# A change to a kernel

A Trainium2 kernel in raw Bass. Each change is traced through the code before it is run; then its result is given, and at the end why.

## The inputs

From the reference program:

~~~python
kernel_name = 'mk_flamingo_gated_d1_seqx_r4_56dd21'
~~~

The reference program's inputs, by name, type and shape:

~~~text
x: float32 [4, 512, 256]
ctx_768: float32 [4, 1601, 192]
g_xattn: float32 [1]
g_ffn: float32 [1]
L0_xattn_Wq: float32 [256, 256]
L0_xattn_bq: float32 [256]
L0_xattn_Wk: float32 [192, 256]
L0_xattn_bk: float32 [256]
L0_xattn_Wv: float32 [192, 256]
L0_xattn_bv: float32 [256]
L0_xattn_W1: float32 [256, 512]
L0_xattn_b1: float32 [512]
L0_xattn_W2: float32 [512, 256]
L0_xattn_b2: float32 [256]
L0_ffn_Wg_s: float32 [512, 256]
L0_ffn_Wu_s: float32 [512, 256]
L0_ffn_Wd_s: float32 [256, 512]
L0_ffn_Wg: float32 [8, 512, 256]
L0_ffn_Wu: float32 [8, 512, 256]
L0_ffn_Wd: float32 [8, 256, 512]
L0_ffn_Wr: float32 [8, 256]
L0_ffn_rb: float32 [8]
~~~

## The kernel

This version passes the check below. Parts that the changes do not touch are left out, as marked.

~~~python
from contextlib import ExitStack
import numpy as np
import concourse.bass as bass
from concourse import mybir
ALU = mybir.AluOpType
ACT = mybir.ActivationFunctionType
AX = mybir.AxisListType
F32 = mybir.dt.float32
F32R = mybir.dt.float32r
I32 = mybir.dt.int32
U32 = mybir.dt.uint32
P = 128
B, N, D = 4, 512, 256
M, C = 1601, 192
H, HD = 16, 16
F1 = 512
E = 8
DMA_RING = 4096
EPS = 1e-5
SCALE = HD ** -0.5
NT = N // P
# ... lines 22 to 28 stand in the diff
FK = F2 // P
TOP = 2
NBLK = (TOP * B * N - E) // P + E
NXB = 4
EARLY = 9
SLOTS = TOP * B * N
COMBINED = 4
# ... lines 36 to 38 left out
LAST = slice(TT - NT, TT)
# ... lines 40 to 44 left out
NR = 3
# ... lines 46 to 49 left out
ROWS = 64
VW = HD + 1
# ... lines 52 to 58 left out
def ends():
    done = []
    for i in range(TT + NBLK + 2):
        t = tile_of(i - 2) if i >= 2 else None
        if t is not None and t in [c for j in range(i) for c in combines(j)]:
            done.append((t, "y_out", i - 1))
        done += [(t, "combined", t + 1) for t in combines(i) if t < EARLY or t + NBLK + 2 <= i]
    return done
def key_rows(mt):
    return min(P, M - mt * P)
def schedule():
# ... lines 70 to 78 left out
    def v_jobs(b):
        return [("V", b, g) for g in range(VJOBS)]
    chunks = [[] for _ in range(UNITS * MT)]
    ahead = []
    for u in range(1, UNITS):
        start = MT * (u - 1) - LEAD
        for n, chunk in enumerate(scores(u)):
# ... lines 86 to 91 left out
    for u in range(UNITS):
        b, hg = divmod(u, 4)
# ... lines 94 to 98 left out
        if hg == 0 and b > 0:
            for dt in range(2):
                at[4 + dt].append(("OT", b - 1, dt))
            for f, mt in enumerate((7, 8, 9, 11)):
                at[mt].append(("W1", b - 1, f))
            at[12].append(("W2", b - 1, 0))
        if hg == 1 and b > 0:
            at[0].append(("W2", b - 1, 1))
        if hg == 1 and b + 1 < B:
# ... lines 108 to 110 left out
        if hg == 2 and b + 1 < B:
            for mt, job in zip((0, 1, 3, 5, 6, 7, 8, 9, 11, 12), k_jobs(b + 1)[5:] + v_jobs(b + 1)):
                at[mt].append(job)
        if u == UNITS - 1:
            for n in range(B - 1):
# ... lines 116 to 121 left out
    parts = [k[6:7], k[7:8], q[1:2]] + [[("V", 0, g, i)] for g in range(VJOBS) for i in range(min(2, MT - 2 * g))]
    for n, pair in enumerate(scores(0)):
        early.append(pair)
        if n % 2 == 1 or n > 9:
            early += parts.pop(0) if parts else []
    for part in parts:
        early += part
    early += [("MX", 0)] + ahead
    b = B - 1
    last = ([("SUM", UNITS - 1), ("OT", b, 0), ("OT", b, 1)] + [("W1", b, f) for f in range(F1 // P)] +
            [("W2", b, 0), ("W2", b, 1)])
    return first, early, [(m // MT, m % MT, chunks[m], others[m]) for m in range(UNITS * MT)], last
def build(nc, I, O):
    with ExitStack() as whole:
        def kept(name, shape):
            return whole.enter_context(nc.sbuf_tensor(name, shape, F32))
        x1 = kept("x1", [P, TT, D])
        stats, mv = kept("stats", [P, TT, 6]), kept("mv", [P, TT, 2])
        veps, power, rstd = kept("veps", [P, TT]), kept("power", [P, TT]), kept("rstd", [P, TT])
        tg = kept("tg", [P, 2])
        ident = kept("ident", [P, P])
# ... lines 143 to 148 stand in the diff
        wgu_s = cold[:, 0:4 * F2].rearrange("p (k n) -> p k n", k=2)
        wd_s = cold[:, 4 * F2:4 * F2 + FK * D].rearrange("p (k n) -> p k n", k=FK)
# ... lines 151 to 157 stand in the diff
        rows = slice(k * P, (k + 1) * P)
        sp.dma_start(gu[:, k, 0:F2], I["WgT"][e, rows, :]).then_inc(done, 16)
        sp.dma_start(gu[:, k, F2:2 * F2], I["WuT"][e, rows, :]).then_inc(done, 16)
    sp.dma_start(down, I["WdT"][e].rearrange("(k p) n -> p k n", p=P)).then_inc(done, 16)
def rstd_on_pool(nc, pool, tiles, mv, veps, rstd, power, ready, at, done, before):
    n = tiles.stop - tiles.start
    pool.wait_ge(ready, at)
    nc.gpsimd.tensor_scalar(veps[:, tiles], mv[:, tiles, 1], EPS, None, ALU.add).then_inc(done, 1)
# ... lines 166 to 172 stand in the diff
                      if item[0] != "S" and (item[0] != "V" or item[3] == 0)]
    order = before + [job for _, _, _, jobs in steps for job in jobs] + last_jobs
    place = {job: n for n, job in enumerate(order)}
    pairs = [item for item in early if item[0] == "S"] + [pair for _, _, chunk, _ in steps for pair in chunk]
    pair_at = {pair: n for n, pair in enumerate(pairs)}
    ring = list(before)
    for u, mt, _, jobs in steps:
# ... lines 180 to 182 left out
    ring_at = {user: n for n, user in enumerate(ring)}
    def bank(user):
        return ring_at[user] % NR
# ... lines 186 to 188 left out
    by_act = [job for job in order if job[0] in ("XT", "V", "OT", "W1")]
    by_dve = [job for job in order if job[0] not in ("XT", "V", "OT", "W1")]
    leading = [job for job in order if job[0] in ("Q", "K")]
    freed = {job: n + 1 for jobs in (by_act, by_dve) for n, job in enumerate(jobs)}
    hi_count = {job: n + 1 for n, job in enumerate(leading)}
    def count(job):
        return place[job] + 1
    with ExitStack() as ctx:
        def sb(name, shape, dt=F32):
            return ctx.enter_context(nc.sbuf_tensor(name, shape, dt))
        def sem(name):
            return ctx.enter_context(nc.semaphore(name))
        s_ps = ctx.enter_context(nc.psum_tensor("s_ps", [P, NSP, 2, 512], F32))
        ring_ps = ctx.enter_context(nc.psum_tensor("ring_ps", [P, NR, 512], F32))
# ... lines 203 to 215 stand in the diff
        kc = parts[:, 4 * N:4 * (N + MP)].rearrange("p (t c n) -> p t c n", t=2, c=2).bitcast(F32R)
        vp = sb("vp", [P, 2, MT, H, VW])
        kst = [sb(f"kst{i}", [P, 2, MP], F32R) for i in range(NKB)]
        qst = [sb(f"qst{i}", [P, 2, N], F32R) for i in range(NKB)]
        warm = sb("warm", [P, TT])
        mpart = sb("mpart", [P, 2, 2, NT, 4])
# ... lines 222 to 226 left out
        onT = sb("onT", [P, NT, H, HD])
        onc = sb("onc", [P, 2, N])
        h1 = sb("h1", [P, F1 // P, N])
        gb2 = sb("gb2", [P, D])
        x_loaded, w_loaded = [sem(f"x_loaded{b}") for b in range(B)], sem("w_loaded")
        qk_loaded = sem("qk_loaded")
# ... lines 233 to 239 stand in the diff
        hi_ready = sem("hi_ready")
        xn_ready = sem("xn_ready")
        s_full, s_free = sem("s_full"), sem("s_free")
        job_full, free_act, free_dve = sem("job_full"), sem("free_act"), sem("free_dve")
        dve_part = sem("dve_part")
        stack_loaded = [sem(f"stack_loaded{i}") for i in range(NKB)]
        row_loaded = [sem(f"row_loaded{i}") for i in range(NKB)]
        mx_ready = sem("mx_ready")
        st_full, exp_done, pv_done, pv_free = sem("st_full"), sem("exp_done"), sem("pv_done"), sem("pv_free")
        xn2_ready = sem("xn2_ready")
        ws_loaded = sem("ws_loaded")
        stats_ready, stats2_ready = sem("stats_ready"), sem("stats2_ready")
# ... lines 252 to 258 stand in the diff
        block = ctx.enter_context(nc.Block())
        @block.sync
        def _(sp):
            def load_x(b):
# ... lines 263 to 274 stand in the diff
            for dst, r0, r1 in ((c0, 0, P), (c1, P, C)):
# ... lines 276 to 283 stand in the diff
                                 ).then_inc(half_loaded, 16)
                sp.wait_ge(free_dve, freed["Q", 0, 0])
                for c, part in ((0, 0), (1, 0), (2, 1)):
                    sp.dma_start(qst[0][c:P:4].bitcast(F32), qc[0:64, 0, part, :].bitcast(F32)
                                 ).then_inc(half_loaded, 16)
                sp.wait_ge(free_dve, freed["K", 0, 0, 3])
                for c, part in ((0, 0), (1, 1), (2, 0)):
                    sp.dma_start(kst[0][c:P:4, :, rest].bitcast(F32), kc[0:64, 0, part, rest].bitcast(F32)
                                 ).then_inc(stack_loaded[0], 16)
            def load_stacks(u):
                b, hg = divmod(u, 4)
                sp.wait_ge(free_dve, max(freed["K", b, hg // 2, 3], freed["Q", b, hg // 2]))
                if u >= NKB:
                    sp.wait_ge(st_full, 4 * MT * (u - NKB + 1))
                rows, dt = slice(64 * (hg % 2), 64 * (hg % 2) + 64), hg // 2
                for c, k_part, q_part in ((0, 0, 0), (1, 1, 0), (2, 0, 1)):
                    sp.dma_start(kst[u % NKB][c:P:4].bitcast(F32), kc[rows, dt, k_part, :].bitcast(F32)
                                 ).then_inc(stack_loaded[u % NKB], 16)
                    sp.dma_start(qst[u % NKB][c:P:4].bitcast(F32), qc[rows, dt, q_part, :].bitcast(F32)
                                 ).then_inc(stack_loaded[u % NKB], 16)
            def load_rows(u):
                sp.wait_ge(free_dve, freed["MX", u])
                sp.dma_start(qst[u % NKB][ROWS - 1:P:ROWS].rearrange("j p n -> j (p n)").bitcast(F32),
                             mneg[:].bitcast(F32)).then_inc(row_loaded[u % NKB], 16)
            sp.wait_ge(pool_ready, 3)
# ... lines 309 to 313 left out
            for b in range(2, B):
                load_x(b)
            for u in range(UNITS):
                b, hg = divmod(u, 4)
# ... lines 318 to 321 left out
                else:
                    sp.wait_ge(xn2_ready, NT * (B - 1))
                    sp.dma_start(rows_dram[0:LAST.start * P, :].rearrange("(t p) d -> p t d", p=P),
                                 xn2[:, 0:LAST.start, :]).then_inc(rows_stored, 16)
                if hg == 2 and b + 2 < B:
                    load_ctx(b + 2)
                if u == UNITS - 2:
                    sp.wait_ge(job_full, count(("V", B - 1, VJOBS - 1)))
                    load_expert(sp, I, E, wgu_s, wd_s, ws_loaded)
            sp.wait_ge(rows_stored, 16)
            sp.wait_ge(ws_loaded, 80)
        @block.gpsimd
        def _(pool):
            nc.gpsimd.memset(power[:], -0.5)
            nc.gpsimd.memset(ident[:], 0.0).then_inc(pool_ready, 1)
            pool.wait_ge(pool_ready, 1)
            nc.gpsimd.affine_select(out=ident[:], in_=ident[:], compare_op=ALU.not_equal, fill=1.0, base=0,
                                    pattern=[[-1, P]], channel_multiplier=1).then_inc(pool_ready, 1)
# ... lines 340 to 343 left out
            last.then_inc(pool_ready, 1)
            first_at, second_at = (1, 2, 3, 5), (4, 6, 7)
            def make_rstd(b):
                rstd_on_pool(nc, pool, slice(b * NT, (b + 1) * NT), mv, veps, rstd, power, var_ready, first_at[b],
                             rstd_ready, 2 * b)
            def normalise(b):
                pool.wait_ge(rstd_ready, 2 * (b + 1))
                pool.wait_ge(job_full, count(("XT", b - 1, 1)))
                for t in range(NT):
                    i = b * NT + t
                    nc.gpsimd.tensor_scalar(xn[:, t, :], x1[:, i, :], mv[:, i, 0:1], rstd[:, i:i + 1],
                                            ALU.subtract, ALU.mult).then_inc(xn_ready, 1)
            def add_bias(b):
                pool.wait_ge(xn_ready, NT * (b + 1))
                pool.wait_ge(var_ready, first_at[b])
                for i in range(b * NT, (b + 1) * NT):
                    nc.gpsimd.tensor_tensor(x1[:, i, :], x1[:, i, :], gb2[:], ALU.add).then_inc(biased, 1)
            def second_norm(b):
                tiles = range(b * NT, (b + 1) * NT)
                rstd_on_pool(nc, pool, slice(b * NT, (b + 1) * NT), mv, veps, rstd, power, var_ready, second_at[b],
                             rstd_ready, 2 * (B + b))
                pool.wait_ge(rstd_ready, 2 * (B + b + 1))
                for t in tiles:
                    nc.gpsimd.tensor_scalar(xn2[:, t, :], x1[:, t, :], mv[:, t, 0:1], rstd[:, t:t + 1],
                                            ALU.subtract, ALU.mult).then_inc(xn2_ready, 1)
            make_rstd(0)
            pool.wait_ge(tanh_done, 1)
            pool.wait_ge(w_loaded, 16 * W_LOADS)
            nc.gpsimd.tensor_scalar(gb2[:], b2[:], tg[:, 0:1], None, ALU.mult).then_inc(gated, 1)
            pool.wait_ge(gated, 1)
            add_bias(0)
# ... lines 375 to 382 stand in the diff
                    add_bias(b + 2)
                if u == UNITS - 3:
                    for v in range(UNITS - NKB, UNITS):
                        pool.wait_ge(stack_loaded[v % NKB], stacks(v))
                    for done in range(B - 2):
                        second_norm(done)
                if u == UNITS - 2:
                    second_norm(B - 2)
# ... lines 391 to 404 stand in the diff
                             (b2[:], I["b2"].partition_broadcast(P)),
                             (gates[:, 0:1], I["g_xattn"].partition_broadcast(P)),
                             (gates[:, 1:2], I["g_ffn"].partition_broadcast(P)),
                             (wr[:], I["WrT"].rearrange("(k p) e -> p k e", p=P)),
                             (rb[:], I["rb"].partition_broadcast(P))):
                act.dma_start(dst, src).then_inc(w_loaded, 16)
            act.wait_ge(qk_loaded, 16 * QK_LOADS)
            nc.scalar.activation(warm[:], power[:], ACT.Identity)
            def take_pv(u):
                act.wait_ge(pv_done, MT * (u + 1))
                if u > 0:
                    act.wait_ge(job_full, count(("SUM", u - 1)))
                nc.scalar.activation(osb[:], pv_ps[:], ACT.Copy).then_inc(pv_free, 1)
            def take(job):
                kind, b = job[0], job[1]
                slot = ring_ps[:, bank(job)]
                if kind == "Q":
                    dt = job[2]
                    if dt == 0 and b > 0:
                        u = 4 * b - 1
                        act.wait_ge(stack_loaded[u % NKB], stacks(u))
                    act.wait_ge(job_full, count(job))
                    nc.scalar.activation(qc[:, dt, 0, :], slot, ACT.Identity, bias=bq[:, dt:dt + 1]
                                         ).then_inc(hi_ready, 1)
# ... lines 429 to 435 stand in the diff
                        act.wait_ge(job_full, count(("Q", b - 1, 1)))
                    act.wait_ge(job_full, count(job))
                    nc.scalar.activation(xnT[:, job[2], :], slot, ACT.Copy).then_inc(free_act, 1)
                elif kind == "V":
                    _, b, g = job
                    mts = min(2, MT - 2 * g)
                    w = key_rows(2 * g + mts - 1)
                    if b >= 2 and g == 0:
                        act.wait_ge(pv_done, 4 * MT * (b - 1))
                    act.wait_ge(job_full, count(job))
                    nc.scalar.activation(vp[0:w, b % 2, 2 * g:2 * g + mts, :, 0:HD],
                                         slot[0:w, 0:mts * D].rearrange("p (m h d) -> p m h d", h=H, d=HD), ACT.Copy
                                         ).then_inc(free_act, 1)
                elif kind == "OT":
# ... lines 450 to 456 stand in the diff
                        act.wait_ge(job_full, count(("W2", b - 1, 1)))
                    act.wait_ge(job_full, count(job))
                    nc.scalar.activation(h1[:, f, :], slot, ACT.Relu, bias=b1[:, f:f + 1]).then_inc(free_act, 1)
            for job in first:
                take(job)
            for job in before[len(first):]:
                take(job)
            act.wait_ge(w_loaded, 16 * W_LOADS)
            nc.scalar.activation(tg[:], gates[:], ACT.Tanh).then_inc(tanh_done, 1)
            def exp(idx):
# ... lines 467 to 471 left out
                nc.scalar.activation(probs[0:w, m % NPB, h, :], ring_ps[0:w, bank(("st", idx)), :], ACT.Exp,
# ... lines 473 to 489 left out
        def _(pe):
            def free_bank(user):
                if user is None:
                    return
                if user[0] == "st":
                    pe.wait_ge(exp_done, user[1] + 1)
                elif user in by_act:
# ... lines 497 to 514 stand in the diff
                slot = ring_ps[:, bank(job)]
                free_bank(bank_owner(job))
                kind = job[0]
                if kind == "XT":
                    _, b, dt = job
                    pe.wait_ge(xn_ready, NT * (b + 1))
                    for t in range(NT):
                        last = nc.tensor.transpose(slot[:, t * P:(t + 1) * P], xn[:, t, dt * P:(dt + 1) * P], ident[:])
                elif kind == "Q":
                    _, b, dt = job
                    pe.wait_ge(free_act, freed["XT", b, 1])
                    for k in range(2):
                        last = nc.tensor.matmul(slot, wq[:, k, dt * P:(dt + 1) * P], xnT[:, k, :],
                                                start=(k == 0), stop=(k == 1))
                elif kind == "K":
# ... lines 530 to 544 stand in the diff
                elif kind == "SUM":
                    pe.wait_ge(pv_free, job[1] + 2)
                    for t in range(NT):
                        last = nc.tensor.transpose(slot[:, t * P:(t + 1) * P], osb[:, t * P:(t + 1) * P], ident[:])
                elif kind == "OT":
                    _, b, dt = job
                    pe.wait_ge(free_dve, freed["SUM", 4 * b + 3])
                    heads = slice(dt * P // HD, (dt + 1) * P // HD)
                    for t in range(NT):
                        last = nc.tensor.transpose(slot[:, t * P:(t + 1) * P],
                                                   onT[:, t, heads, :].rearrange("p h d -> p (h d)"), ident[:])
                elif kind == "XT2":
                    _, b, k = job
                    pe.wait_ge(xn2_ready, NT * (b + 1))
                    for t in range(NT):
                        last = nc.tensor.transpose(slot[:, t * P:(t + 1) * P],
                                                   xn2[:, b * NT + t, k * P:(k + 1) * P], ident[:])
                elif kind == "LG":
                    b = job[1]
                    pe.wait_ge(free_dve, freed["XT2", b, 1])
                    for t in range(NT):
                        at = (b * NT + t) * P
                        for k in range(2):
                            last = nc.tensor.matmul(slot[:, t * E:(t + 1) * E], xn2T[:, k, at:at + P],
                                                    wr[:, k, :], start=(k == 0), stop=(k == 1))
                elif kind == "W1":
                    _, b, f = job
                    pe.wait_ge(free_act, freed["OT", b, 1])
                    for k in range(2):
                        last = nc.tensor.matmul(slot, w1[:, k, f * P:(f + 1) * P], onc[:, k, :],
                                                start=(k == 0), stop=(k == 1))
                elif kind == "W2":
                    _, b, half = job
                    pe.wait_ge(free_act, freed["W1", b, F1 // P - 1])
                    for i in range(2):
                        t = 2 * half + i
                        for k in range(F1 // P):
                            last = nc.tensor.matmul(slot[:, i * D:(i + 1) * D], h1[:, k, t * P:(t + 1) * P],
                                                    w2[:, k, :], start=(k == 0), stop=(k == F1 // P - 1))
                last.then_inc(job_full, 1)
            def score(pair):
# ... lines 586 to 593 left out
                for i in range(NT) if t == NT else (t,):
                    for j in range(2):
                        rows = slice(64 * j, 64 * j + ROWS - 1)
                        out = (s_ps[:, n % NSP, j, i * STAIL:(i + 1) * STAIL] if t == NT else
                               s_ps[:, n % NSP, j, 0:SFULL])
                        keys = slice(q * SFULL, MP if t == NT else (q + 1) * SFULL)
                        last = nc.tensor.matmul(out, qst[u % NKB][rows, p, i * P:(i + 1) * P],
                                                kst[u % NKB][rows, p, keys], start=True, stop=True)
                        if t < NT or i == NT - 1:
                            last.then_inc(s_full, 1)
            def st(idx):
# ... lines 605 to 610 left out
                rows = slice(64 * (h % 2), 64 * (h % 2) + ROWS)
                nc.tensor.matmul(ring_ps[0:w, bank(("st", idx)), :], kst[u % NKB][rows, h // 2, mt * P:mt * P + w],
                                 qst[u % NKB][rows, h // 2, :], start=True, stop=True).then_inc(st_full, 1)
            def pv(m):
                u, mt = divmod(m, MT)
                b, hg = divmod(u, 4)
                w = key_rows(mt)
                pe.wait_ge(exp_done, 4 * (m + 1))
                if mt == 0:
                    pe.wait_ge(free_act, freed["V", b, VJOBS - 1])
                    pe.wait_ge(pv_free, u + 1)
                values = vp[0:w, b % 2, mt].rearrange("p h o -> p (h o)")
                for h in range(4):
                    c0 = VW * (4 * hg + h)
                    c1 = min(c0 + 32, VW * H)
                    last = nc.tensor.matmul(pv_ps[32 * h:32 * h + c1 - c0, :], values[:, c0:c1],
# ... lines 627 to 633 stand in the diff
                    score(item)
                elif item[0] == "V":
                    half_value(item[2], item[3])
                else:
                    do(item)
            pe.wait_ge(free_dve, freed["MX", 0])
            pe.wait_ge(free_act, freed["V", 0, VJOBS - 1])
# ... lines 641 to 656 left out
            pv(MT * UNITS - 1)
            for job in last_jobs:
                do(job)
        @block.vector
        def _(dve):
            parts = [0]
            def own(ins):
# ... lines 664 to 672 stand in the diff
                for i in range(NT):
                    last = nc.vector.bn_stats(stats[:, i, :], x1[:, i, :])
                own(last)
                for i in range(NT):
                    last = nc.vector.bn_aggr(mv[:, i, :], stats[:, i, :])
                last.then_inc(var_ready, 1)
            def statistics(b, mt):
                if 1 <= mt <= NT:
                    dve.wait_ge(x_loaded[b], 16)
                    i = b * NT + mt - 1
                    nc.vector.bn_stats(stats[:, i, :], x1[:, i, :]).then_inc(stats_ready, 1)
                if mt == NT + 1:
                    dve.wait_ge(stats_ready, NT * b)
                    for t in range(b * NT, (b + 1) * NT):
                        last = nc.vector.bn_aggr(mv[:, t, :], stats[:, t, :])
                    last.then_inc(var_ready, 1)
            first_statistics()
            dve.wait_ge(qk_loaded, 16 * QK_LOADS)
            def normalise():
                dve.wait_ge(rstd_ready, 2)
                for t in range(NT):
                    nc.vector.tensor_scalar(xn[:, t, :], x1[:, t, :], mv[:, t, 0:1], rstd[:, t:t + 1],
                                            ALU.subtract, ALU.mult).then_inc(xn_ready, 1)
            def second_statistics(b, mt):
                i = b * NT + mt - 1
                if 1 <= mt <= NT:
                    dve.wait_ge(free_dve, freed["W2", b, 1])
                    nc.vector.bn_stats(stats[:, i, :], x1[:, i, :]).then_inc(stats2_ready, 1)
                if mt == NT + 1:
                    dve.wait_ge(stats2_ready, NT * (b + 1))
                    for t in range(b * NT, (b + 1) * NT):
                        last = nc.vector.bn_aggr(mv[:, t, :], stats[:, t, :])
                    last.then_inc(var_ready, 1)
            def top_of(pair):
# ... lines 707 to 716 left out
                if (p, t) == (1, NT):
                    dve.wait_ge(s_free, n + 1)
                    if u >= 1:
                        dve.wait_ge(job_full, count(("MX", u - 1)))
                    nc.vector.tensor_reduce(mx[:], mpart[:].rearrange("p j i t q -> p (j i) t q"), AX.X, ALU.max).then_inc(mx_ready, 1)
            def do(job):
                slot = ring_ps[:, bank(job)]
                kind = job[0]
                if kind in ("XT", "V", "OT", "W1"):
                    return
                dve.wait_ge(job_full, count(job))
                if kind == "LG":
                    at = job[1] * NT
                    nc.vector.tensor_tensor(logit[:, at:at + NT], slot[:, 0:NT * E].rearrange("p (t e) -> p t e", e=E),
                                            rb[:, None, :].to_broadcast([P, NT, E]), ALU.add
                                            ).then_inc(free_dve, 1)
                elif kind == "XT2":
                    _, b, k = job
                    nc.vector.tensor_copy(xn2T[:, k, b * N:(b + 1) * N], slot).then_inc(free_dve, 1)
                elif kind == "Q":
                    _, b, dt = job
                    dve.wait_ge(hi_ready, hi_count[job])
                    nc.vector.scalar_tensor_tensor(out=qc[:, dt, 1, :], in0=slot, scalar=bq[:, dt:dt + 1],
                                                   in1=qc[:, dt, 0, :].bitcast(F32), op0=ALU.add, op1=ALU.subtract
# ... lines 741 to 749 stand in the diff
                    u = job[1]
                    if u >= 1:
                        dve.wait_ge(row_loaded[(u - 1) % NKB], ROW_LOADS * ((u - 1) // NKB + 1))
                    nc.vector.tensor_scalar(mneg[:], slot[0:16, 0:P], -1.0, None, ALU.mult).then_inc(free_dve, 1)
                elif kind == "SUM":
                    u = job[1]
                    b, hg = divmod(u, 4)
                    if hg == 0 and b > 0:
                        dve.wait_ge(job_full, count(("OT", b - 1, 1)))
                    sums = slot.rearrange("p (t h j) -> p t h j", t=NT, h=4)
                    own(nc.vector.reciprocal(rden[:], sums[:, :, :, HD]))
                    nc.vector.tensor_tensor(onT[:, :, 4 * hg:4 * hg + 4, :], sums[:, :, :, 0:HD],
                                            rden[:, :, :, None].to_broadcast([P, NT, 4, HD]), ALU.mult
                                            ).then_inc(free_dve, 1)
                elif kind == "W2":
                    _, b, half = job
                    dve.wait_ge(biased, NT * (b + 1))
                    at = b * NT + 2 * half
                    nc.vector.scalar_tensor_tensor(out=x1[:, at:at + 2, :].rearrange("p t d -> p (t d)"), in0=slot,
                                                   scalar=tg[:, 0:1],
                                                   in1=x1[:, at:at + 2, :].rearrange("p t d -> p (t d)"),
                                                   op0=ALU.mult, op1=ALU.add).then_inc(free_dve, 1)
            normalise()
            for item in first + early:
                if item[0] == "S":
                    top_of(item)
                elif item[0] != "V":
                    do(item)
            for u, mt, chunk, jobs in steps:
                b, hg = divmod(u, 4)
# ... lines 780 to 785 left out
                if hg == 0 and b + 1 < B:
                    statistics(b + 1, mt)
                if hg == 3 and b > 0:
# ... lines 789 to 791 left out
def experts(nc, I, O, x1, stats, mv, veps, power, rstd, tg, ident, rows_dram, picked_dram, shared):
    xn2, xn2T, wgu_s, wd_s, wr, rb, logit = shared
    with ExitStack() as ctx:
        def sb(name, shape, dt=F32):
            return ctx.enter_context(nc.sbuf_tensor(name, shape, dt))
        def sem(name):
            return ctx.enter_context(nc.semaphore(name))
# ... lines 799 to 803 left out
        wd = sb("wd", [P, E, FK, D])
# ... lines 805 to 826 left out
        xb, xbT = sb("xb", [P, NXB, D]), sb("xbT", [P, 2, 2, P])
        ysb = sb("ysb", [P, NXB, D])
# ... lines 829 to 840 left out
        picked = wgu[:, 0:B].rearrange("p b k n -> p b (k n)").rearrange("p b (c t d) -> p b c t d", c=2, d=D)
# ... lines 842 to 858 left out
        picked_loaded = [sem(f"picked_loaded{b}") for b in range(B)]
# ... lines 860 to 863 left out
        def _(sp):
            for e in range(E):
                load_expert(sp, I, e, wgu[:, e], wd[:, e], w_e[e])
            for i in range(NXB):
                sp.wait_ge(y_stored[i], 16 * ((NBLK - 1 - i) // NXB + 1))
            for b in range(B):
                for c in range(2):
                    at = c * B * N + b * N
                    sp.dma_start(picked[:, b, c], picked_dram[at:at + N, :].rearrange("(t p) d -> p t d", p=P)
                                 ).then_inc(picked_loaded[b], 16)
            for t, last, count in ends():
                sp.wait_ge(y_out if last == "y_out" else combined, count)
                sp.dma_start(O["out"][t // NT, (t % NT) * P:(t % NT + 1) * P, :], x1[:, t, :]).then_inc(out_done, 16)
            sp.wait_ge(out_done, 16 * TT)
        @block.gpsimd
        def _(pool):
# ... lines 880 to 886 left out
            nc.gpsimd.iota(id_i[:], pattern=[[B * N, 2], [P, TT]], base=1, channel_multiplier=1).then_inc(consts, 1)
            nc.gpsimd.iota(trash_i[:], pattern=[[P, NBLK]], base=SLOTS + 1, channel_multiplier=1).then_inc(consts, 1)
            rstd_on_pool(nc, pool, LAST, mv, veps, rstd, power, ln, 1, sq, 0)
            def gather(r):
                if r >= NXB:
                    pool.wait_ge(t_full, r - NXB + 1)
                pool.indirect_dma_start(xb[:, r % NXB, :], None, rows_dram[:],
# ... lines 894 to 907 left out
        def _(act):
# ... lines 909 to 913 left out
            def take_ht(i):
# ... lines 915 to 917 left out
                nc.scalar.activation(hT[:, i % 2].rearrange("p k n -> p (k n)"), ht_ps[:, i % 2, :],
                                     ACT.Copy).then_inc(ht_copied, 1)
            for i in range(JOBS + 1):
                if i < JOBS:
                    silu(i)
                if i == 0:
                    act.wait_ge(xn2_ready, NT)
                    act.dma_start(rows_dram[LAST.start * P:LAST.stop * P, :].rearrange("(t p) d -> p t d", p=P),
# ... lines 926 to 932 left out
        def _(pe):
            owners = {}
            def turn_last():
                pe.wait_ge(xn2_ready, NT)
                for k, bank in enumerate((t_ps, y_ps)):
                    for t in range(NT):
                        last = nc.tensor.transpose(bank[:, t * P:(t + 1) * P],
                                                   xn2[:, LAST.start + t, k * P:(k + 1) * P], ident[:])
# ... lines 941 to 965 left out
            def turn_block(r):
# ... lines 967 to 969 left out
                for k in range(2):
                    last = nc.tensor.transpose(t_ps[:, k * P:(k + 1) * P], xb[:, r % NXB, k * P:(k + 1) * P], ident[:])
# ... lines 972 to 994 left out
            def turn_hidden(i):
# ... lines 996 to 998 left out
                for k in range(FK):
                    last = nc.tensor.transpose(ht_ps[:, i % 2, k * P:(k + 1) * P], h_sb[:, i % 2, k * P:(k + 1) * P],
                                               ident[:])
                last.then_inc(ht_full, 1)
            def down(i):
# ... lines 1004 to 1007 left out
                for k in range(FK):
                    w = wd_s[:, k, :] if tile_of(i) is not None else wd[:, bass.ds(owners[r], 1), k, :]
                    last = nc.tensor.matmul(y_ps[:, 0:D], hT[:, i % 2, k, :], w, start=(k == 0), stop=(k == FK - 1))
# ... lines 1011 to 1029 left out
        def _(dve):
# ... lines 1031 to 1036 left out
            for t in last_tiles:
                last = nc.vector.bn_stats(stats[:, t, :], x1[:, t, :])
            own(last)
            for t in last_tiles:
                last = nc.vector.bn_aggr(mv[:, t, :], stats[:, t, :])
            last.then_inc(ln, 1)
            dve.wait_ge(sq, 2)
            for t in last_tiles:
                nc.vector.tensor_scalar(xn2[:, t, :], x1[:, t, :], mv[:, t, 0:1], rstd[:, t:t + 1],
                                        ALU.subtract, ALU.mult).then_inc(xn2_ready, 1)
# ... lines 1047 to 1051 left out
            nc.vector.tensor_scalar(rows_f[:], count_f[:], float(P), None, ALU.mult)
            nc.vector.tensor_scalar(thr[:], count_f[:, 0:TT], float(P), None, ALU.mult)
            nc.vector.tensor_scalar(tri[:], tri_i[:], 0.0, None, ALU.is_gt)
            def take_last():
                dve.wait_ge(turned, 1)
                for k, bank in enumerate((t_ps, y_ps)):
                    nc.vector.tensor_copy(xn2T[:, k, LAST.start * P:LAST.stop * P], bank[:]).then_inc(xn2T_ready, 1)
# ... lines 1059 to 1078 left out
            def make_slots():
# ... lines 1080 to 1092 left out
                own(nc.vector.tensor_tensor(below[:], tri[:], nblk[:, None, :].to_broadcast([P, E, E]), ALU.mult))
                own(nc.vector.tensor_reduce(base[:], below[:], AX.X, ALU.add))
                own(nc.vector.tensor_scalar(base[:], base[:], float(P), None, ALU.mult))
# ... lines 1096 to 1098 left out
                for c in range(2):
                    own(nc.vector.tensor_tensor(pick[:], hot[:, c], pos[:], ALU.mult))
# ... lines 1101 to 1104 left out
                own(nc.vector.tensor_tensor(first_row[:], slot_f[:], lane[:], ALU.subtract))
            def make_hot(g):
# ... lines 1107 to 1109 left out
                tiles = slice(t, t + HOT)
# ... lines 1111 to 1114 left out
                nc.vector.tensor_tensor(hot_blk[:, c, tiles], in_blk[:],
                                        ids[:, c, tiles, None].to_broadcast([P, HOT, NCOL]), ALU.mult
                                        ).then_inc(hot_ready, 1)
            def make_lists():
                dve.wait_ge(held_full, 1)
                own(nc.vector.tensor_copy(held[:], t_ps[:, 3 * TT * E:3 * TT * E + NBLK]))
                own(nc.vector.tensor_scalar(second[:], held[:], float(B * N), float(-B * N), ALU.is_gt, ALU.mult))
# ... lines 1122 to 1128 left out
                own(nc.vector.scalar_tensor_tensor(out=pad[:], in0=held[:], scalar=0.0, in1=trash[:],
                                                   op0=ALU.is_equal, op1=ALU.mult))
# ... lines 1131 to 1133 left out
                own(nc.vector.tensor_scalar(gated[:], top[:, :, 0:2], tg[:, 1:2], None, ALU.mult))
            def hidden(i):
# ... lines 1136 to 1138 left out
                nc.vector.tensor_tensor(h_sb[:, i % 2, :], s_sb[:, i % 2, :], gu_ps[:, i % 2, 1, :],
                                        ALU.mult).then_inc(h_ready, 1)
# ... lines 1141 to 1145 left out
            def take_y(i):
                dve.wait_ge(y_full, i + 1)
                r, t = i - EARLY, tile_of(i)
                if t is not None:
                    if t >= EARLY and i + 2 > EARLY + NBLK + 3 + t // COMBINED:
                        dve.wait_ge(combined, t + 1)
                    nc.vector.scalar_tensor_tensor(out=x1[:, t, :], in0=y_ps[:, 0:D], scalar=tg[:, 1:2],
                                                   in1=x1[:, t, :], op0=ALU.mult, op1=ALU.add).then_inc(y_out, 1)
# ... lines 1154 to 1156 left out
                nc.vector.tensor_copy(ysb[:, r % NXB, :], y_ps[:, 0:D]).then_inc(y_out, 1)
            def combine(i):
                for c in range(2):
                    for t in combines(i):
# ... lines 1161 to 1165 left out
                        nc.vector.scalar_tensor_tensor(out=x1[:, t, :], in0=picked[:, t // NT, c, t % NT, :],
                                                       scalar=gated[:, t, c:c + 1], in1=x1[:, t, :], op0=ALU.mult,
# ... lines 1168 to 1189 left out
def turn(a, how):
    if how == "stacks":
        return by_stacks(a)
    if how == "stack columns":
        return by_stacks(a).reshape(-1, P).T
    if how == "columns":
        return a.reshape(-1, P).T
    return np.transpose(a, how) if how else a
_INS = {
# ... lines 1199 to 1205 stand in the diff
    "WgT": (("L0_ffn_Wg", "L0_ffn_Wg_s"), (0, 2, 1)), "WuT": (("L0_ffn_Wu", "L0_ffn_Wu_s"), (0, 2, 1)),
    "WdT": (("L0_ffn_Wd", "L0_ffn_Wd_s"), (0, 2, 1)),
    "WrT": ("L0_ffn_Wr", (1, 0)), "rb": ("L0_ffn_rb", None),
}
def kernel(**inputs):
    import concourse.bacc as bacc
    from concourse.bass_utils import run_bass_kernel_spmd
# ... lines 1213 to 1223 left out
    out = nc.dram_tensor("out_0", (B, N, D), F32, kind="ExternalOutput").ap()
# ... lines 1225 to 1227 left out
~~~

## The check

Each version is built for the chip and then run in the instruction-level simulator with its race detector on. The run must end, and the outputs must be finite and agree with the reference within bounds. A version can fail by a data race, a semaphore race, a deadlock, NaN or inf, wrong values, a read of memory that it has not written, or a refusal by the build. The simulator fills memory that was never written with NaN and refuses most reads of bytes that still belong to an earlier tile.

## Change 1, to the kernel above

~~~diff
--- before.py
+++ after.py
@@ -22,7 +22,7 @@
 TT = B * NT
 MT = (M + P - 1) // P
 MP = 1604
-KCH = MP // 4
+KCUT = (0, 402, 804, 1204, MP)
 VJOBS = (MT + 1) // 2
 UNITS = B * H // 4
 F2 = 512
@@ -143,6 +143,8 @@
         rows_dram = nc.dram_tensor("rows", (B * N, D), F32).ap()
         picked_dram = nc.dram_tensor("picked", (SLOTS + NBLK * P, D), F32).ap()
         parts = kept("parts", [P, 4 * (N + MP)])
+        with nc.sbuf_tensor("c0_lo", [P, MP], F32R) as c0_lo:
+            pass
         cold = kept("cold", [P, 2 * MP])
         xn2 = parts[:, 0:TT * D].rearrange("p (t d) -> p t d", d=D)
         xn2T = parts[:, TT * D:2 * TT * D].rearrange("p (k n) -> p k n", k=2)
@@ -151,7 +153,7 @@
         wr, rb = kept("wr", [P, 2, E]), kept("rb", [P, E])
         logit = kept("logit", [P, TT, E])
         shared = (xn2, xn2T, wgu_s, wd_s, wr, rb, logit)
-        attention(nc, I, x1, stats, mv, veps, power, rstd, tg, ident, rows_dram, parts, cold, shared)
+        attention(nc, I, x1, stats, mv, veps, power, rstd, tg, ident, rows_dram, parts, cold, c0_lo, shared)
         experts(nc, I, O, x1, stats, mv, veps, power, rstd, tg, ident, rows_dram, picked_dram, shared)
 def load_expert(sp, I, e, gu, down, done):
     for k in range(2):
@@ -166,7 +168,7 @@
     pool.wait_ge(done, before + 1)
     nc.gpsimd.tensor_tensor(rstd[:, tiles], veps[:, tiles], power[:, 0:n], ALU.pow).then_inc(done, 1)
 def attention(nc, I, x1, stats, mv, veps, power, rstd, tg, ident, rows_dram,
-              parts, cold, shared):
+              parts, cold, c0_lo, shared):
     xn2, xn2T, wgu_s, wd_s, wr, rb, logit = shared
     first, early, steps, last_jobs = schedule()
     before = first + [item[0:3] if item[0] == "V" else item for item in early
@@ -203,13 +205,19 @@
         pv_ps = ctx.enter_context(nc.psum_tensor("pv_ps", [P, 512], F32))
         gates = sb("gates", [P, 2])
         wq = sb("wq", [P, 2, D])
-        wk0, wk1 = sb("wk0", [P, D]), sb("wk1", [P, D])
-        wv0, wv1 = sb("wv0", [P, D]), sb("wv1", [P, D])
+        with nc.sbuf_tensor("w_rest", [P, 4 * D], F32R) as w_rest:
+            wk0_lo, wv0_lo, wk1_lo, wv1_lo = (w_rest[:, i * D:(i + 1) * D] for i in range(4))
+        w_kv = sb("w_kv", [P, 4 * D])
+        wk0, wv0, wk1, wv1 = (w_kv[:, i * D:(i + 1) * D] for i in range(4))
         bq, bk, b1 = sb("bq", [P, 2]), sb("bk", [P, 2]), sb("b1", [P, F1 // P])
         b2 = sb("b2", [P, D])
         w1 = sb("w1", [P, 2, F1])
         w2 = sb("w2", [P, F1 // P, D])
         c0, c1 = cold[:, 0:MP], cold[:, MP:2 * MP]
+        c0_hi, c1_both = sb("c0_hi", [P, MP], F32R), sb("c1_both", [P, MP], F32R)
+        wk0_hi, wv0_hi = sb("wk0_hi", [P, D], F32R), sb("wv0_hi", [P, D], F32R)
+        wk1_twice, wv1_twice = sb("wk1_twice", [P, D], F32R), sb("wv1_twice", [P, D], F32R)
+        bv = sb("bv", [P, 2])
         xn = sb("xn", [P, NT, D])
         xnT = sb("xnT", [P, 2, N])
         qc = parts[:, 0:4 * N].rearrange("p (t c n) -> p t c n", t=2, c=2).bitcast(F32R)
@@ -233,7 +241,8 @@
         ctx_loaded = sem("ctx_loaded")
         ctx_begun = sem("ctx_begun")
         half_loaded = sem("half_loaded")
-        padded = sem("padded")
+        ctx_hi, ctx_lo = sem("ctx_hi"), sem("ctx_lo")
+        w_hi, w_lo = sem("w_hi"), sem("w_lo")
         pool_ready = sem("pool_ready")
         var_ready, rstd_ready = sem("var_ready"), sem("rstd_ready")
         tanh_done = sem("tanh_done")
@@ -252,7 +261,7 @@
         biased = sem("biased")
         gated = sem("gated")
         rows_stored = sem("rows_stored")
-        QK_LOADS, W_LOADS = 5, 11
+        QK_LOADS, W_LOADS = 6, 12
         STACK_LOADS, ROW_LOADS = 16 * 6, 16
         def stacks(u):
             return STACK_LOADS * (u // NKB + 1) - (STACK_LOADS // 2 if u % NKB == 0 else 0)
@@ -263,12 +272,11 @@
                 sp.dma_start(x1[:, b * NT:(b + 1) * NT, :],
                              I["x"][b].rearrange("(t p) d -> p t d", p=P)).then_inc(x_loaded[b], 16)
             def load_ctx(b):
-                if b > 0:
-                    sp.wait_ge(job_full, count(("V", b - 1, VJOBS - 1)))
-                for dst, r0, r1 in ((c0, 0, P), (c1, P, C)):
-                    sp.dma_start(dst[0:r1 - r0, 0:M], I["ctxT"][b, r0:r1, :]).then_inc(ctx_loaded, 16)
-                    sp.dma_start(dst[0:r1 - r0, M:MP], I["ctxT"][b, r0:r1, 2 * M - MP:M]).then_inc(ctx_loaded, 16)
-            cut = 2 * KCH
+                sp.wait_ge(job_full, count(("V", b - 1, VJOBS - 1)))
+                for dst, r0, r1 in ((c0, 0, P), (c1[0:C - P], P, C), (c1[C - P:P], P, C)):
+                    sp.dma_start(dst[:, 0:M], I["ctxT"][b, r0:r1, :]).then_inc(ctx_loaded, 16)
+                    sp.dma_start(dst[:, M:MP], I["ctxT"][b, r0:r1, 2 * M - MP:M]).then_inc(ctx_loaded, 16)
+            cut = KCUT[2]
             sp.dma_start(c0[:, 0:cut], I["ctxT"][0, 0:P, 0:cut]).then_inc(ctx_begun, 16)
             sp.dma_start(c1[0:C - P, 0:cut], I["ctxT"][0, P:C, 0:cut]).then_inc(ctx_begun, 16)
             load_x(0)
@@ -276,8 +284,8 @@
                 sp.dma_start(dst[0:r1 - r0, cut:M], I["ctxT"][0, r0:r1, cut:M]).then_inc(ctx_loaded, 16)
                 sp.dma_start(dst[0:r1 - r0, M:MP], I["ctxT"][0, r0:r1, 2 * M - MP:M]).then_inc(ctx_loaded, 16)
             def load_first_stacks():
-                half = slice(0, 2 * KCH)
-                rest = slice(2 * KCH, MP)
+                half = slice(0, KCUT[2])
+                rest = slice(KCUT[2], MP)
                 sp.wait_ge(free_dve, freed["K", 0, 0, 1])
                 for c, part in ((0, 0), (1, 1), (2, 0)):
                     sp.dma_start(kst[0][c:P:4, :, half].bitcast(F32), kc[0:64, 0, part, half].bitcast(F32)
@@ -375,8 +383,30 @@
             make_rstd(1)
             normalise(1)
             add_bias(1)
+            def round_to(hi, raw, done):
+                nc.gpsimd.tensor_scalar(hi, raw, 1.0, None, ALU.mult).then_inc(done, 1)
+            def rest_of(lo, raw, hi, done):
+                nc.gpsimd.tensor_tensor(lo, raw, hi.bitcast(F32), ALU.subtract).then_inc(done, 1)
+            pool.wait_ge(job_full, count(("V", 0, VJOBS - 1)))
+            for raw, hi in ((wk0, wk0_hi), (wv0, wv0_hi), (wk1, wk1_twice), (wv1, wv1_twice)):
+                round_to(hi[:], raw, w_hi)
+            pool.wait_ge(w_hi, 4)
+            for raw, hi, lo, rows in ((wk0, wk0_hi, wk0_lo, P), (wv0, wv0_hi, wv0_lo, P),
+                                      (wk1, wk1_twice, wk1_lo, C - P), (wv1, wv1_twice, wv1_lo, C - P)):
+                rest_of(lo[0:rows], raw[0:rows], hi[0:rows, :], w_lo)
+            def part_ctx(b, q):
+                cols = slice(KCUT[q], KCUT[q + 1])
+                pool.wait_ge(ctx_loaded, 64 + 96 * b)
+                round_to(c0_hi[:, cols], c0[:, cols], ctx_hi)
+                round_to(c1_both[:, cols], c1[:, cols], ctx_hi)
+                pool.wait_ge(ctx_hi, 8 * (b - 1) + 2 * (q + 1))
+                rest_of(c0_lo[:, cols], c0[:, cols], c0_hi[:, cols], ctx_lo)
+                rest_of(c1_both[C - P:P, cols], c1[C - P:P, cols], c1_both[C - P:P, cols], ctx_lo)
             for u in range(UNITS):
                 b, hg = divmod(u, 4)
+                if hg == 1 and b + 1 < B:
+                    for q in range(4):
+                        part_ctx(b + 1, q)
                 if hg == 3 and b + 2 < B:
                     make_rstd(b + 2)
                     normalise(b + 2)
@@ -391,14 +421,12 @@
         @block.scalar
         def _(act):
             for dst, src in ((wk0[:], I["Wk"][0:P, :]), (wk1[0:C - P, :], I["Wk"][P:C, :]),
-                             (bk[:], I["bk"]),
+                             (wk1[C - P:P, :], I["Wk"][P:C, :]), (bk[:], I["bk"]),
                              (wq[:], I["Wq"].rearrange("(k p) n -> p k n", p=P)),
                              (bq[:], I["bq"])):
                 act.dma_start(dst, src).then_inc(qk_loaded, 16)
-            act.wait_ge(pool_ready, 1)
-            act.wait_ge(padded, 2)
             for dst, src in ((wv0[:], I["Wv"][0:P, :]), (wv1[0:C - P, :], I["Wv"][P:C, :]),
-                             (wv1[C - P:C - P + 1, :], I["bv"].partition_broadcast(1)),
+                             (wv1[C - P:P, :], I["Wv"][P:C, :]), (bv[:], I["bv"]),
                              (w1[:], I["W1"].rearrange("(k p) n -> p k n", p=P)),
                              (w2[:], I["W2"].rearrange("(k p) n -> p k n", p=P)),
                              (b1[:], I["b1"]),
@@ -429,7 +457,7 @@
                 elif kind == "K":
                     _, b, dt, q = job
                     act.wait_ge(job_full, count(job))
-                    nc.scalar.activation(kc[:, dt, 0, q * KCH:(q + 1) * KCH], slot[:, 0:KCH], ACT.Identity,
+                    nc.scalar.activation(kc[:, dt, 0, KCUT[q]:KCUT[q + 1]], slot[:, 0:KCUT[q + 1] - KCUT[q]], ACT.Identity,
                                          bias=bk[:, dt:dt + 1]).then_inc(hi_ready, 1)
                 elif kind == "XT":
                     if b > 0:
@@ -450,7 +478,8 @@
                     if b > 0:
                         act.wait_ge(job_full, count(("W1", b - 1, F1 // P - 1)))
                     act.wait_ge(job_full, count(job))
-                    nc.scalar.activation(onc[:, job[2], :], slot, ACT.Copy).then_inc(free_act, 1)
+                    nc.scalar.activation(onc[:, job[2], :], slot, ACT.Identity, bias=bv[:, job[2]:job[2] + 1]
+                                         ).then_inc(free_act, 1)
                 elif kind == "W1":
                     f = job[2]
                     if b > 0:
@@ -497,18 +526,21 @@
                     pe.wait_ge(free_act, freed[user])
                 else:
                     pe.wait_ge(free_dve, freed[user])
-            def value_tile(slot, mt):
+            def value_tile(slot, b, mt):
                 w, i = key_rows(mt), mt % 2
-                for k, (c, wv) in enumerate(((c0, wv0), (c1, wv1))):
+                products = (((c0, wv0), (c1[0:C - P], wv1[0:C - P])) if b == 0 else
+                            ((c0_hi, wv0_hi), (c0_hi, wv0_lo), (c0_lo, wv0_hi),
+                             (c1_both, wv1_twice), (c1_both[0:C - P], wv1_lo[0:C - P])))
+                for k, (c, wv) in enumerate(products):
                     last = nc.tensor.matmul(slot[0:w, i * D:(i + 1) * D], c[:, mt * P:mt * P + w], wv[:, :],
-                                            start=(k == 0), stop=(k == 1))
+                                            start=(k == 0), stop=(k == len(products) - 1))
                 return last
             def half_value(g, i):
                 if i == 0:
                     free_bank(bank_owner(("V", 0, g)))
                 if (g, i) == (0, 0):
                     pe.wait_ge(w_loaded, 16 * W_LOADS)
-                last = value_tile(ring_ps[:, bank(("V", 0, g))], 2 * g + i)
+                last = value_tile(ring_ps[:, bank(("V", 0, g))], 0, 2 * g + i)
                 if i == 1 or 2 * g + 1 == MT:
                     last.then_inc(job_full, 1)
             def do(job):
@@ -530,15 +562,22 @@
                     _, b, dt, q = job
                     if b == 0:
                         pe.wait_ge(ctx_begun, 32)
-                    if b > 0 or q >= 2:
-                        pe.wait_ge(ctx_loaded, 64 * (b + 1))
-                    for k, (w, c) in enumerate(((wk0, c0), (wk1, c1))):
-                        last = nc.tensor.matmul(slot[:, 0:KCH], w[:, dt * P:(dt + 1) * P],
-                                                c[:, q * KCH:(q + 1) * KCH], start=(k == 0), stop=(k == 1))
+                        if q >= 2:
+                            pe.wait_ge(ctx_loaded, 64)
+                        products = ((wk0, c0), (wk1[0:C - P], c1[0:C - P]))
+                    else:
+                        pe.wait_ge(w_lo, 4)
+                        pe.wait_ge(ctx_lo, 8 * (b - 1) + 2 * (q + 1))
+                        products = ((wk0_hi, c0_hi), (wk0_lo, c0_hi), (wk0_hi, c0_lo),
+                                    (wk1_twice, c1_both), (wk1_lo[0:C - P], c1_both[0:C - P]))
+                    for k, (w, c) in enumerate(products):
+                        last = nc.tensor.matmul(slot[:, 0:KCUT[q + 1] - KCUT[q]], w[:, dt * P:(dt + 1) * P],
+                                                c[:, KCUT[q]:KCUT[q + 1]], start=(k == 0),
+                                                stop=(k == len(products) - 1))
                 elif kind == "V":
                     _, b, g = job
                     for mt in range(2 * g, min(2 * g + 2, MT)):
-                        last = value_tile(slot, mt)
+                        last = value_tile(slot, b, mt)
                 elif kind == "MX":
                     pe.wait_ge(mx_ready, job[1] + 1)
                     last = nc.tensor.transpose(slot[0:16, 0:P], mx[:].rearrange("p h t -> p (h t)"), ident[:])
@@ -627,7 +666,6 @@
                                             probs[0:w, m % NPB, h, :], start=(mt == 0), stop=(mt == MT - 1))
                 last.then_inc(pv_done, 1)
             pe.wait_ge(pool_ready, 2)
-            pe.wait_ge(padded, 3)
             pe.wait_ge(qk_loaded, 16 * QK_LOADS)
             for item in first + early:
                 if item[0] == "S":
@@ -664,9 +702,6 @@
                 parts[0] += 1
                 ins.then_inc(dve_part, 1)
                 dve.wait_ge(dve_part, parts[0])
-            nc.vector.memset(wk1[64:P, :], 0.0).then_inc(padded, 1)
-            nc.vector.memset(wv1[64:P, :], 0.0).then_inc(padded, 1)
-            nc.vector.memset(c1[64:P, :], 1.0).then_inc(padded, 1)
             nc.vector.memset(pv_ps[:], 0.0).then_inc(pv_free, 1)
             def first_statistics():
                 dve.wait_ge(x_loaded[0], 16)
@@ -741,9 +776,10 @@
                                                    ).then_inc(free_dve, 1)
                 elif kind == "K":
                     _, b, dt, q = job
-                    cols = slice(q * KCH, (q + 1) * KCH)
+                    cols = slice(KCUT[q], KCUT[q + 1])
                     dve.wait_ge(hi_ready, hi_count[job])
-                    nc.vector.scalar_tensor_tensor(out=kc[:, dt, 1, cols], in0=slot[:, 0:KCH], scalar=bk[:, dt:dt + 1],
+                    nc.vector.scalar_tensor_tensor(out=kc[:, dt, 1, cols], in0=slot[:, 0:KCUT[q + 1] - KCUT[q]],
+                                                   scalar=bk[:, dt:dt + 1],
                                                    in1=kc[:, dt, 0, cols].bitcast(F32), op0=ALU.add, op1=ALU.subtract
                                                    ).then_inc(free_dve, 1)
                 elif kind == "MX":
@@ -1199,7 +1235,7 @@
     "x": ("x", None), "g_xattn": ("g_xattn", None), "g_ffn": ("g_ffn", None),
     "Wq": ("L0_xattn_Wq", "stacks"), "bq": ("L0_xattn_bq", "stack columns"),
     "Wk": ("L0_xattn_Wk", "stacks"), "bk": ("L0_xattn_bk", "stack columns"),
-    "Wv": ("L0_xattn_Wv", None), "bv": ("L0_xattn_bv", None),
+    "Wv": ("L0_xattn_Wv", None), "bv": ("L0_xattn_bv", "columns"),
     "W1": ("L0_xattn_W1", None), "b1": ("L0_xattn_b1", "columns"),
     "W2": ("L0_xattn_W2", None), "b2": ("L0_xattn_b2", None),
     "ctxT": ("ctx_768", (0, 2, 1)),
~~~

### Trace

1. Hunks in order.
   - `KCH` becomes `KCUT = (0, 402, 804, 1204, MP)`.
   - `c0_lo` (F32R, [P, MP]) is opened and closed just before `cold`. It is passed to `attention`.
   - `w_rest` is opened and closed just before `w_kv`. New SBUF: `c0_hi`, `c1_both`, `wk0_hi`, `wv0_hi`, `wk1_twice`, `wv1_twice`, `bv`.
   - `padded` goes; `ctx_hi`, `ctx_lo`, `w_hi`, `w_lo` arrive. `QK_LOADS` is 6, `W_LOADS` 12.
   - `load_ctx` always waits and issues six DMAs. The first-stack cuts move to 804.
   - Pool gains weight splitting and `part_ctx`.
   - ACT loads `wk1`/`wv1` twice, loads `bv` as columns, and loses two waits. The K and OT evacuations change.
   - PE gets product lists and loses the `padded` wait.
   - DVE loses three memsets; its K slices change.
   - `bv` is turned to "columns".

2. `KCUT`: widths are 402, 402, 400, 400, all even, total 1604 = MP, each under 512 fp32, one bank. ACT, PE and DVE all use `KCUT[q]:KCUT[q + 1]`. The first context load covers 0:804, exactly q = 0 and 1, under `pe.wait_ge(ctx_begun, 32)`; q ≥ 2 waits for `ctx_loaded` 64, which is four DMAs of 16. Consistent. Whether an unprinted constant used `KCH` cannot be seen, and nothing is assumed about it.

3. Does `c0_lo` share bytes with the wrong buffer? It is closed and `cold` is then opened at the same stack level, so its MP words are meant to be `c0 = cold[:, 0:MP]`. `rest_of(c0_lo[:, cols], c0[:, cols], c0_hi[:, cols], ctx_lo)` then subtracts in place, element on element. `w_rest` has the order wk0, wv0, wk1, wv1, the same order as `w_kv`. The address reuse itself is the allocator's; the layout agrees with the intention.

4. `ctx_loaded` values: batch 0 gives 64, each later load 6 × 16 = 96. `pool.wait_ge(ctx_loaded, 64 + 96 * b)` asks 160, 256, 352 for b = 1, 2, 3. Each is the full total of all DMAs issued up to that batch, so no partial completion can meet it.

5. Pool counters: each `part_ctx` adds 2 to `ctx_hi` and 2 to `ctx_lo`. The wait `8 * (b - 1) + 2 * (q + 1)` gives 2 for (1,0), 10 for (2,0), 24 for (3,3). PE uses the same formula on `ctx_lo`. V(b) has no wait of its own, but `k_jobs(b + 1)[5:] + v_jobs(b + 1)` places it after the last K on PE, which already waited for q = 3 and for `w_lo` 4.

6. Can Pool overwrite `c0_hi` while PE still reads it? For b = 2, the 256 arrives only after `load_ctx(2)`, and that waits `job_full` for V(1, 6). K(1) and V(1) are thus complete. The same wait protects `c0`/`c0_lo` from the DMA. Weights: `pool.wait_ge(job_full, count(("V", 0, VJOBS - 1)))` precedes any overwrite of `wk0` or `wv0`; the K(0) jobs lie before the V items in `early`. It also carries `qk_loaded` to Pool through PE. That hazard is closed.

7. Arithmetic: `c1` rows 0:64 and 64:128 hold the same context rows. `c1_both` ends as hi above and lo below; `wk1_twice` is hi in both halves. So one product gives hi·hi + hi·lo, and `(wk1_lo[0:C - P], c1_both[0:C - P])` adds lo·hi. The `c0` list has the same three terms. The dropped lo·lo term is tiny. For b = 0, 64-row slices remove the need for padding, and row 64's bias is replaced by `bias=bv[:, ...]` on OT: the normalised probabilities sum to 1, so adding bv afterwards is equal. `bv` becomes [128, 2] and is covered by ACT's `w_loaded` wait before tanh.

8. Could the added Pool work deadlock? At u = 1 Pool needs V(0,6) and `ctx_loaded` 160; SP's load needs V(0,6) too, with no K(1) in that chain. At u = 3 `make_rstd(2)` needs `var_ready` 3, from DVE's `statistics(2, 5)` in u = 4; `part_ctx(2)` follows for K(2) of u = 5. At u = 7 it needs 5, from u = 8, before K(3) in u = 9. No cycle appears in the printed part; SP lines 309-313 and 318-321 are unseen.

9. Removed waits, with what each carried. PE `padded, 3` covered DVE's memsets of `wk1`, `wv1` and `c1`, all deleted. `pv_ps` is still covered by `pe.wait_ge(pv_free, u + 1)`. ACT `padded, 2` covered its DMAs into memset rows, also deleted.

10. ACT `act.wait_ge(pool_ready, 1)` remains. Who needed it? Pool runs `nc.gpsimd.memset(power[:], -0.5)` with no increment, then the memset of `ident` with `.then_inc(pool_ready, 1)`. ACT later runs `nc.scalar.activation(warm[:], power[:], ACT.Identity)`. After the diff the ACT stream before that read is: six DMAs on `qk_loaded`, twelve on `w_loaded`, `act.wait_ge(qk_loaded, 16 * QK_LOADS)`, then the read. Does `qk_loaded` imply the memset? Those DMAs are issued by ACT itself from DRAM inputs into weight tiles, with nothing from Pool in front. So no chain runs from the Pool write of `power` to the ACT read. The Trainium skill's architecture page states that engines run in parallel and synchronize only through semaphores. This pair is therefore an unordered write and read of the same SBUF bytes.

11. Is another edge left? SP's `pool_ready, 3` and PE's `pool_ready, 2` are waits on other engines, and ACT waits for neither engine before `warm`. The first ACT job wait comes afterwards, in `take(job)`. In time the memset probably ends well before the loads, so the value read is likely -0.5 and finite; the missing order is there on every schedule regardless.

12. Space: about 16.5 KiB per partition is added (2 × 6416 + 4 × 1024 + 8 bytes); the total cannot be formed from printed lines. Pool operands are all SBUF and the engine is legal for them; 64-row starts are on a quadrant.

13. Weighing: splitting, counters and aliasing hold in the printed lines. The certain fault is the lost order between Pool's memset of `power` and ACT's warm-up read, which the race detector should report as a data race. A space refusal would come earlier but rests on nothing visible. The forecast is a data race on `power`.

Verdict before the run: it fails with a data race (chance of passing: 9 in 100).

### Result

The version failed with a data race.

~~~text
RaceCondition: Single-core race (core 0)
READ(power) without proper synchronization with prior op WRITE(power) which is Pool instruction #5, but this READ is only synchronized with Pool instructions through #4.
Prior Instruction I-258 :  PL Memset out=[dt.float32@power_set:[[16, 128], [1, 16]]] mode=Const constant=3204448256 
Current Instruction I-466 : ACT Activation wait:S[qk_loaded]>=96 out=[dt.float32@warm_set:[[16, 128], [1, 16]]] in=[dt.float32@power_set:[[16, 128], [1, 16]], 0, 1, 0] func=ActivationFunctionType.Identity 
~~~

## Trying a fix

Step 10 found this fault. The message's write is Pool instruction #5, I-258, the memset of `power`; its read is I-466, ACT's warm-up, with only `qk_loaded` >= 96. The removed `act.wait_ge(pool_ready, 1)` must return, directly before that read, since the DMAs do not need it.

~~~diff
--- before.py
+++ after.py
@@ -438,4 +438,5 @@
                 act.dma_start(dst, src).then_inc(w_loaded, 16)
             act.wait_ge(qk_loaded, 16 * QK_LOADS)
+            act.wait_ge(pool_ready, 1)
             nc.scalar.activation(warm[:], power[:], ACT.Identity)
             def take_pv(u):
~~~

The first `pool_ready` increment sits on Pool's memset of `ident`, behind the memset of `power`, and the parent kernel passed with the same wait. Pool raises it without needing ACT, so no cycle arises, and no count or space total changes. The remaining risk is a fault the first one hid, in the new Pool splitting, the shared bytes of `c0_lo` and `w_rest`, or the numbers. The traced counters hold, so a pass is likely. Chance of passing: 85 in 100.

The patched version failed with a data race.

~~~text
RaceCondition: Serialization hazard (Pool instruction with Q7 core 4 reading SBUF partitions 64-79 then Pool instruction with Q7 core 0 reading SBUF partitions 64-79): the earlier instruction is Pool instruction #43 and engine Pool is only synchronized with Pool instructions through #42 when the current instruction issues; two Q7 cores both reading, or both writing, the same 16 SBUF partitions at the same time can corrupt data and hang the Pool engine (seen on trn2 hardware). Make the Pool engine wait for the earlier instruction's completion before it issues the current one.
Earlier instruction:
I-315 :  PL TensorTensor wait:S[ctx_hi]>=2 out=[dt.float32r@c0_lo_set:[[1604, 128], [1, 402]]] in=[dt.float32@cold_set:[[3208, 128], [1, 402]], dt.float32@c0_hi_set:[[1604, 128], [1, 402]]] op=AluOpType.subtract  update:S[ctx_lo]++1
Current instruction:
[cut]
~~~

### A second try, on top of the first

The race on `power` is gone; a fault that it hid now shows. I-315, Pool instruction #43, is `rest_of(c0_lo[:, cols], ...)` on 128 partitions, where core 4 reads 64-79. The message is cut before the current instruction, but the next on Pool is `rest_of(c1_both[C - P:P, cols], ...)`, which starts at partition 64, so core 0 reads 64-79. Only `ctx_hi` >= 2 is awaited, and #43 raises `ctx_lo`. The change's two lines set it off. The same slip follows: the next quarter's `round_to` starts at partition 0 behind the operand at 64. Pool must wait on both sides: `ctx_lo` at 8 * (b - 1) + 2 * q + 1, then one more. The weight slices start at 0 and need nothing.

~~~diff
--- before.py
+++ after.py
@@ -402,5 +402,7 @@
                 pool.wait_ge(ctx_hi, 8 * (b - 1) + 2 * (q + 1))
                 rest_of(c0_lo[:, cols], c0[:, cols], c0_hi[:, cols], ctx_lo)
+                pool.wait_ge(ctx_lo, 8 * (b - 1) + 2 * q + 1)
                 rest_of(c1_both[C - P:P, cols], c1[C - P:P, cols], c1_both[C - P:P, cols], ctx_lo)
+                pool.wait_ge(ctx_lo, 8 * (b - 1) + 2 * (q + 1))
             for u in range(UNITS):
                 b, hg = divmod(u, 4)
~~~

For b = 1, q = 0 the waits ask 1 and 2; for b = 3, q = 3 they ask 23 and 24, each the exact count of Pool's own earlier increments. Pool alone raises `ctx_lo`, so neither wait can block on another engine, and PE's counts are untouched. Both changes of core mapping are then closed. What remains is another hidden fault, such as a further race on the shared bytes or wrong values from the split products. Chance of passing: 85 in 100.

The patched version passed the check.

The run confirms that both races are gone and that the counts fit; the patched version was not run on a chip. The patch cures both faults and gives up the overlap between Q7 cores around the 64-row subtraction, which is the hazard itself. The `pool_ready` wait was tried alone and removed the first race. The two `ctx_lo` waits were tried only together, so no run proves either one alone. The printed lines show no other place to mend.

## Why change 1 failed

The first rule, from the Trainium skill's architecture page, is that engines order only through semaphores. Before the change, `act.wait_ge(pool_ready, 1)` stood ahead of the warm-up read. Pool issues the `power` memset before the `ident` memset that raises the count, so the count of 1 covered both. The pair without that wait is unordered on a chip too. Whether output would suffer there is unclear: the printed lines write `warm` but show no reader of it, and some lines are left out.

The second rule is that a Pool compute instruction counts its Q7 cores from the start partition of its operand. Operands that start at 0 and at 64 put different cores on partitions 64 to 127, and that hazard is real on trn2. The Trainium skill's GPSIMD page adds that consecutive Pool instructions are not a barrier between the cores. Before the change Pool had no `part_ctx`, so this switch of start partition did not arise there.

The trace in hindsight. The forecast was right. Step 10 decided it: it asked who had needed the deleted `pool_ready` wait and found no chain through `qk_loaded`. Its load counts hold when recounted: six DMAs make 96, and `w_loaded` has twelve.

Step 11's reading that the value is probably already -0.5 is a guess about timing and was not tested.

The trace missed the second fault. Step 12 took the 64-row starts as legal because they lie on a quadrant, and step 13's claim that the splitting holds in the printed lines was false; neither asked which Q7 core serves which partitions. The counts of step 5 hold and needed no change, but those on `ctx_lo` order PE behind Pool and not Pool behind itself.

Step 8 rests partly on left-out lines, among them the placing of the K jobs. Steps 3 and 12 left the address reuse and the space total open, and the build got past allocation. The patched version ran to the end with values within bounds, which supports the arithmetic of step 7 and the absence of a deadlock in step 8.

To carry over. When a change deletes a semaphore wait along with the setup it seemed to serve, list every later read or write on that engine that the wait also ordered, including throwaway warm-up reads of a tile another engine memsets, and check that something else still orders it.
